# A change to a kernel

A Trainium2 kernel in raw Bass. Each change is traced through the code before it is run; then its result is given, and at the end why.

## The inputs

From the reference program:

~~~python
kernel_name = 'mk_seq_postln_d1_jaxref_r4_5f6fe2'
~~~

The reference program's inputs, by name, type and shape:

~~~text
L0_attn_x: float32 [2, 2048, 256]
L0_attn_Wq: float32 [256, 1024]
L0_attn_Wk: float32 [256, 1024]
L0_attn_Wv: float32 [256, 1024]
L0_attn_Wproj: float32 [1024, 256]
L0_attn_q_rms_w: float32 [64]
L0_attn_k_rms_w: float32 [64]
L0_attn_omega: float32 [16]
L0_attn_u: float32 [16, 64]
L0_ffn_w1_w: float32 [1024, 256]
L0_ffn_w1_s: float32 [1024]
L0_ffn_w2_w: float32 [1024, 256]
L0_ffn_w2_s: float32 [1024]
L0_ffn_h1_w: float32 [1024, 1024]
L0_ffn_h1_s: float32 [1024]
L0_ffn_h2_w: float32 [1024, 1024]
L0_ffn_h2_s: float32 [1024]
L0_ffn_w3_w: float32 [256, 1024]
L0_ffn_w3_s: float32 [256]
~~~

## The kernel

This version passes the check below. Parts that the changes do not touch are left out, as marked.

~~~python
import concourse.bass as bass
from concourse import mybir
from contextlib import ExitStack
F32 = mybir.dt.float32
F32R = mybir.dt.float32r
ACT = mybir.ActivationFunctionType
ALU = mybir.AluOpType
AX = mybir.AxisListType
B, T, C = 2, 2048, 256
H, D = 16, 64
HID = 1024
P = 128
TT = T // P
KC = C // P
QB = 512
NQB = T // QB
TQ = QB // P
NEG = -1.0e30
EPS_RMS, EPS_U, EPS_LN = 1e-5, 1e-6, 1e-5
CQ, CK, CG, CV = 0, D, 2 * D, 2 * D + 1
WCOLS = 3 * D + 2
ONE = WCOLS - 1
R_BIAS, R_SHIFT = D, 96
UNITS = [(qb, kt) for qb in range(NQB) for kt in range(TQ * (qb + 1))]
MAXES = [(qt, kc) for qt in range(TT) for kc in range(qt // TQ + 1)]
NU, NM = len(UNITS), len(MAXES)
LAG = 2
PR = 4
NPJ = TT // 2
# ... lines 30 to 76 stand in the diff
    with ctx:
        def sb(name, shape, dt=F32):
            return ctx.enter_context(nc.sbuf_tensor(name, shape, dt))
        def pb(name):
            return ctx.enter_context(nc.psum_tensor(name, [P, 512], F32))
        def sem(name):
            return ctx.enter_context(nc.semaphore(name))
        ident = sb("ident", [P, P])
# ... lines 85 to 88 left out
        acc = sb("acc", [P, TT, C])
        xt_hi = sb("xt_hi", [P, KC, T], F32R)
        xt_lo = sb("xt_lo", [P, KC, T], F32R)
        w_in = sb("w_in", [P, KC, WCOLS])
# ... lines 93 to 99 stand in the diff
        q_twice = [sb(f"q_twice{i}", [P, T], F32R) for i in range(2)]
        k_ext = [sb(f"k_ext{i}", [P, T], F32R) for i in range(2)]
        q_ext = [sb(f"q_ext{i}", [P, T], F32R) for i in range(2)]
        q_max = [sb(f"q_max{i}", [P, T], F32R) for i in range(2)]
        bias = [sb(f"bias{i}", [P, TT, NQB]) for i in range(2)]
        away = sb("away", [P, TT, NQB])
# ... lines 106 to 110 left out
        wp_in = sb("wp_in", [P, C])
        wp_hi = sb("wp_hi", [P, C], F32R)
        wp_lo = sb("wp_lo", [P, C], F32R)
        sumsq = sb("sumsq", [P, 2, TT])
        mean_sq = sb("mean_sq", [P, 2, TT])
        rs = sb("rs", [P, 2, TT])
        power = sb("power", [P, 2 * TT])
# ... lines 118 to 122 left out
        recip = sb("recip", [P, TQ])
# ... lines 124 to 126 left out
        omega_eff = sb("omega_eff", [P, H])
        slopes = sb("slopes", [P, H])
        u_gate = sb("u_gate", [P, H, D])
        u_norm = sb("u_norm", [P, 2, H])
        half = sb("half", [P, H])
        one = sb("one", [P, KC])
# ... lines 133 to 139 left out
        ps_y = pb("ps_y")
        s_par = sem("s_par")
        s_cg = sem("s_cg")
        s_cv = sem("s_cv")
        s_ce = sem("s_ce")
# ... lines 145 to 151 stand in the diff
        wp_load = sem("wp_load")
        wp_done = sem("wp_done")
        pj_full = sem("pj_full")
        pj_free = sem("pj_free")
        sq_done = sem("sq_done")
        ss_part = sem("ss_part")
        ms_done = sem("ms_done")
        rs_done = sem("rs_done")
        nrm = sem("nrm")
        gate = sem("gate")
        gate_e = sem("gate_e")
        tok_done = sem("tok_done")
        tr_full = sem("tr_full")
        tr_free = sem("tr_free")
        qk_hi = sem("qk_hi")
        dup = [sem(f"dup{i}") for i in range(NQB)]
        mx_full = sem("mx_full")
        mx_free = sem("mx_free")
        nm_done = sem("nm_done")
        st_full = sem("st_full")
        ex_done = sem("ex_done")
        pv_done = sem("pv_done")
        rc_done = sem("rc_done")
        y_done = sem("y_done")
        ym_full = sem("ym_full")
        ym_free = sem("ym_free")
        yt_done = sem("yt_done")
        bn_done = sem("bn_done")
        lnv_done = sem("lnv_done")
# ... lines 181 to 199 stand in the diff
            for w, src in ((rms_in[:, 0, :], q_rms_w), (rms_in[:, 1, :], k_rms_w), (omega_eff[:], omega),
                           (u_gate[:].rearrange("p h d -> p (h d)"), u.rearrange("h d -> (h d)"))):
                sp.dma_start(w, src.partition_broadcast(P)).then_inc(s_par, 16)
            def load_weights(n, h):
                sp.wait_ge(w_done, 1 + 2 * n)
# ... lines 205 to 236 stand in the diff
            def link(ins):
                made[0] += 1
                ins.then_inc(s_cg, 1)
                gp.wait_ge(s_cg, made[0])
            link(nc.gpsimd.memset(ident[:], 0.0))
            link(nc.gpsimd.memset(mask_f[:], 0.0))
            link(nc.gpsimd.memset(k_tok[:], 0.0))
            link(nc.gpsimd.memset(q_tok[:], 0.0))
            link(nc.gpsimd.memset(y_tok[:], 0.0))
            link(nc.gpsimd.memset(power[:], -0.5))
# ... lines 247 to 253 stand in the diff
                link(nc.gpsimd.memset(slopes[:, h:h + 1], 2.0 ** (-0.5 * (h + 1))))
            link(nc.gpsimd.affine_select(out=ident[:], in_=ident[:], compare_op=ALU.not_equal, fill=1.0, base=0,
                                        pattern=[[-1, P]], channel_multiplier=1))
            link(nc.gpsimd.affine_select(out=mask_f[:, 0, :], in_=mask_f[:, 0, :], compare_op=ALU.is_ge, fill=NEG,
# ... lines 258 to 271 left out
                               allow_small_or_imprecise_dtypes=True))
            assert made[0] == GP_CONSTANTS
            gp.wait_ge(s_cv, 2)
# ... lines 275 to 336 stand in the diff
                        off = max(0, kt - TQ * qb) * P
# ... lines 338 to 369 stand in the diff
                e, s, z, p, r = (g[:, i, :] for i in (1, 2, 3, 4, 5))
                link(nc.vector.tensor_scalar(s, e, 2.0, None, ALU.add))
                link(nc.vector.reciprocal(r, s))
# ... lines 373 to 381 left out
            def link(ins):
                count[0] += 1
                ins.then_inc(s_cv, 1)
                dve.wait_ge(s_cv, count[0])
# ... lines 386 to 409 left out
            dve.sem_inc(wg_done, 1)
            dve.sem_inc(ms_done, 1)
            dve.sem_inc(gate, 1)
            dve.sem_inc(tr_free, 1)
            dve.sem_inc(mx_free, 2)
            dve.sem_inc(nm_done, 1)
            dve.sem_inc(y_done, 1)
# ... lines 417 to 474 stand in the diff
                        cols = slice((i // 2) * QB, (i // 2 + 1) * QB)
                        dve.wait_ge(qk_hi, 1 + 2 * NQB * m + i + 1)
                        dst, hi = ((k_split[s][D:P, cols], k_ext[s]), (q_ext[s][0:D, cols], q_max[s]))[i % 2]
                        nc.vector.tensor_tensor(dst, ps_t[0:D, :], hi[0:D, cols].bitcast(F32), ALU.subtract).then_inc(tr_free, 1)
                    if step[0] == "max":
                        v = step[1]
                        qt, kc = MAXES[v]
                        width = min(QB, (qt + 1) * P - kc * QB)
                        dve.wait_ge(mx_full, NM * m + v + 1)
                        if v == 0:
                            dve.wait_ge(nm_done, 1 + NQB * m)
                        nc.vector.tensor_reduce(maxes[:, qt, kc:kc + 1], ps_m[v % 2][:, 0:width], AX.X, ALU.max).then_inc(mx_free, 1)
                    if step[0] == "negmax":
                        qb = step[1]
                        dve.wait_ge(mx_free, 2 + NM * m + group_end(qb))
                        nc.vector.tensor_reduce(neg_max[:, qb * TQ:(qb + 1) * TQ], maxes[:, qb * TQ:(qb + 1) * TQ, 0:qb + 1],
                                                AX.X, ALU.max, negate=True).then_inc(nm_done, 1)
                    if step[0] == "shift":
                        qb = step[1]
                        dve.wait_ge(tr_full, 1 + NTR * m + 2 * NQB + qb + 1)
                        nc.vector.tensor_copy(q_ext[s][R_SHIFT:R_SHIFT + 1, qb * QB:(qb + 1) * QB],
                                              ps_t[R_SHIFT:R_SHIFT + 1, :]).then_inc(tr_free, 1)
                    if step[0] == "divide":
                        qb = step[1]
                        pv = ps_v[:, 0:TQ * (D + 1)].rearrange("p (t c) -> p t c", t=TQ)
                        dve.wait_ge(pv_done, BEFORE + NU * n + len([1 for q, _ in UNITS if q <= qb]))
                        dve.wait_ge(y_done, 1 + NQB * n + qb)
                        nc.vector.reciprocal(recip[:], pv[:, :, D]).then_inc(rc_done, 1)
                        dve.wait_ge(rc_done, NQB * n + qb + 1)
                        nc.vector.tensor_tensor(y_tok[:, qb * TQ:(qb + 1) * TQ, second * D:(second + 1) * D],
                                                pv[:, :, 0:D], recip[:].unsqueeze(2).broadcast_to([P, TQ, D]), ALU.mult).then_inc(y_done, 1)
# ... lines 506 to 537 stand in the diff
            pe.sem_inc(pj_full, 1)
# ... lines 539 to 563 stand in the diff
                        diag = kt >= TQ * qb
                        off = max(0, kt - TQ * qb) * P
# ... lines 566 to 571 stand in the diff
                        k = slice(kt * P, (kt + 1) * P)
                        nc.tensor.matmul(out, k_split[second][:, k], q_twice[second][:, q], start=True, stop=False)
                        last = nc.tensor.matmul(out, k_ext[second][:, k], q_ext[second][:, q], start=False, stop=not diag)
# ... lines 575 to 577 left out
                    if step[0] == "values":
                        u_ = step[1]
                        qb, kt = UNITS[u_]
                        pe.wait_ge(ex_done, BEFORE + NU * n + u_ + 1)
                        if kt == 0:
                            pe.wait_ge(y_done, 1 + NQB * n + qb)
# ... lines 584 to 599 stand in the diff
                                                 [((xt_hi[:, k, tok], xt_lo[:, k, tok]), (w_hi[:, k, :], w_lo[:, k, :]))
                                                  for k in range(KC)])
                        last.then_inc(pj_full, 1)
                    if step[0] == "turn":
                        i = step[1]
                        if i == 0:
                            pe.wait_ge(gate, 1 + GATE * (m + 1))
                        pe.wait_ge(tr_free, 1 + NTR * m + i)
# ... lines 608 to 611 left out
                    if step[0] == "max":
                        v = step[1]
                        qt, kc = MAXES[v]
                        if kc == 0 and qt % TQ == 0:
                            pe.wait_ge(qk_hi, 1 + 2 * NQB * m + 2 * (qt // TQ) + 2)
                        pe.wait_ge(mx_free, 2 + NM * m + v + 1 - 2)
# ... lines 618 to 624 left out
                    if step[0] == "shift":
                        qb = step[1]
                        pe.wait_ge(nm_done, 1 + NQB * m + qb + 1)
                        pe.wait_ge(tr_free, 1 + NTR * m + 2 * NQB + qb)
                        for t in range(TQ):
                            col = neg_max[:, qb * TQ + t:qb * TQ + t + 1]
                            last = nc.tensor.matmul(ps_t[:, t * P:(t + 1) * P], col.broadcast_to([P, P]), ident_r[:],
                                                    start=True, stop=True)
# ... lines 633 to 651 stand in the diff
NT = NTOK // P
STAGES = 4
AR = 4
# ... lines 655 to 657 left out
        last = nc.tensor.matmul(out, a, c, start=i == 0, stop=i == len(terms) - 1)
    return last
def stage_target(item, half, table):
    hi, lo, row, narrow = table[item]
# ... lines 662 to 665 left out
def ffn_up(nc, x1_dram, w1_w, w1_s, w2_w, w2_s, h1_w, h1_s, a_dram):
    ctx = ExitStack()
    with ctx:
        def sb(name, shape, dt=F32):
            return ctx.enter_context(nc.sbuf_tensor(name, shape, dt))
        def pb(name):
            return ctx.enter_context(nc.psum_tensor(name, [P, 512], F32))
        def sem(name):
            return ctx.enter_context(nc.semaphore(name))
        ident = sb("up_ident", [P, P])
# ... lines 676 to 698 left out
        xt_hi = sem("up_xt_hi")
# ... lines 700 to 730 left out
        def _(sp):
# ... lines 732 to 744 left out
        def _(gp):
# ... lines 746 to 750 left out
        def _(act):
# ... lines 752 to 760 left out
            def turn_x(i):
                for e in range(2):
                    act.wait_ge(xt_full, 2 * i + e + 1)
                    nc.scalar.activation(x_hi[:, :, 2 * e * P:2 * (e + 1) * P],
                                         ps_t[e][:].rearrange("p (k t) -> p k t", k=KC), ACT.Copy).then_inc(xt_hi, 1)
# ... lines 766 to 781 left out
        def _(dve):
# ... lines 783 to 792 left out
            def turn_x(i):
                for e in range(2):
                    dve.wait_ge(xt_hi, 2 * i + e + 1)
                    cut = slice(2 * e * P, 2 * (e + 1) * P)
                    nc.vector.tensor_tensor(x_lo[:, :, cut], ps_t[e][:].rearrange("p (k t) -> p k t", k=KC),
                                            x_hi[:, :, cut].bitcast(F32), ALU.subtract).then_inc(xt_free, 1)
# ... lines 799 to 810 left out
        def _(pe):
# ... lines 812 to 821 left out
            def turn_x(i):
                pe.wait_ge(x_load, 16 * (i + 1))
                for e in range(2):
                    pe.wait_ge(xt_free, 2 * i + e + 1)
                    for k in range(KC):
                        for t in range(2):
                            last = nc.tensor.transpose(ps_t[e][:, (2 * k + t) * P:(2 * k + t + 1) * P],
                                                       x_tok[:, 2 * e + t, k * P:(k + 1) * P], ident[:])
                    last.then_inc(xt_full, 1)
# ... lines 831 to 852 left out
def ffn_down(nc, a_dram, x1_dram, h2_w, h2_s, w3_w, w3_s, out):
    ctx = ExitStack()
    with ctx:
        def sb(name, shape, dt=F32):
            return ctx.enter_context(nc.sbuf_tensor(name, shape, dt))
        def pb(name):
            return ctx.enter_context(nc.psum_tensor(name, [P, 512], F32))
        def sem(name):
            return ctx.enter_context(nc.semaphore(name))
        ident = sb("dn_ident", [P, P])
# ... lines 863 to 875 left out
        rs = sb("dn_rs", [P, 2, NT])
        power = sb("dn_power", [P, NT])
# ... lines 878 to 897 left out
        bn_done = sem("dn_bn_done")
        var_done = sem("dn_var_done")
        rs_done = sem("dn_rs_done")
        ln_done = sem("dn_ln_done")
# ... lines 902 to 1083 left out
~~~

## The check

Each version is built for the chip and then run in the instruction-level simulator with its race detector on. The run must end, and the outputs must be finite and agree with the reference within bounds. A version can fail by a data race, a semaphore race, a deadlock, NaN or inf, wrong values, a read of memory that it has not written, or a refusal by the build. The simulator fills memory that was never written with NaN and refuses most reads of bytes that still belong to an earlier tile.

## Change 1, to the kernel above

~~~diff
--- before.py
+++ after.py
@@ -30,47 +30,57 @@
 NTR = 2 * NQB + NQB
 NYM = 3
 NXT = TT // 2
-YMB = NXT + (H // 2) * NQB * NYM
-GATE = 24
+PAIRS = H // 2
+OUTS = NQB * NYM
+GATE = 23
+GP_CONSTANTS = 20 + H + 2
 BEFORE = 2 * NU
-GP_CONSTANTS = 22 + H
 def group_end(qb):
     return sum(1 for qt, _ in MAXES if qt // TQ <= qb)
-def segment_steps(main, prep, second):
-    steps = []
-    prep_at = {}
-    if prep:
-        for j in range(NPJ):
-            prep_at.setdefault(j, []).append(("project", j))
-        prep_at.setdefault(8, []).append(("square",))
-        prep_at.setdefault(11, []).append(("sumsq",))
-        prep_at.setdefault(17, []).append(("normalise",))
-        for i in range(2 * NQB):
-            prep_at.setdefault(19 + i, []).append(("turn", i))
-        v = 0
-        first, last = 22, NU - 1
-        for qb in range(NQB):
-            n = group_end(qb) - v
-            for w in range(n):
-                at = first + (v + w) * (last - first) // (NM - 1)
-                at = max(at, 19 + 2 * qb + 2)
-                prep_at.setdefault(at, []).append(("max", v + w))
-            v += n
-            prep_at.setdefault(at, []).append(("negmax", qb))
-            prep_at.setdefault(min(max(at + 1, 19 + 2 * NQB), NU + 1), []).append(("shift", qb))
-    for u in range(NU + LAG + 1):
-        if main and u < NU:
+def segment_steps(main, turned, projected, more, odd, new_x):
+    extra = []
+    if turned:
+        extra += [(0.0, ("values in",)), (0.0, ("bias",))]
+        extra += [(0.01 + 0.03 * i, ("turn", i)) for i in range(2 * NQB)]
+        last_turn = 0.01 + 0.03 * (2 * NQB - 1)
+        for v, (qt, kc) in enumerate(MAXES):
+            qb = qt // TQ
+            at = max(0.10 + 0.84 * v / (NM - 1), 0.01 + 0.03 * (2 * qb + 1) + 0.02)
+            extra.append((at, ("max", v)))
+            if v + 1 == group_end(qb):
+                extra.append((at, ("negmax", qb)))
+                extra.append((max(at + 0.02, last_turn + 0.02 + 0.001 * qb), ("shift", qb)))
+    if new_x:
+        extra += [(0.005 + 0.028 * j, ("new x", j)) for j in range(NXT)]
+    if projected:
+        extra += [(0.26 + 0.025 * j, ("project", j)) for j in range(NPJ)]
+        extra += [(0.47, ("square",)), (0.56, ("sumsq",)), (0.57, ("power",)), (0.72, ("gate a",)), (0.75, ("gate exp",)),
+                  (0.79, ("gate b",)), (0.86, ("gate c",))]
+    if more:
+        extra += [(0.60, ("weights",))]
+    if main and not odd:
+        extra += [(0.12, ("output weights",))]
+    extra.sort(key=lambda e: e[0])
+    if not main:
+        return [step for _, step in extra]
+    length = [min(TQ, TQ * (qb + 1) - kt) for qb, kt in UNITS]
+    total = sum(length)
+    steps, done, outs = [], 0, []
+    for u in range(NU + LAG):
+        if u < NU:
             steps.append(("scores", u))
-        if main and LAG <= u < NU + LAG:
+            done += length[u]
+        if u >= LAG:
             steps.append(("values", u - LAG))
             qb, kt = UNITS[u - LAG]
             if kt == TQ * (qb + 1) - 1:
                 steps.append(("divide", qb))
-                if second:
-                    for i in range(NYM):
-                        prep_at.setdefault(min(u + 1 + i, NU + LAG), []).append(("out", qb, i))
-        if main or prep:
-            steps.extend(prep_at.get(u, []))
+                if odd:
+                    outs += [(u + 1 + 2 * i, ("out", qb, i)) for i in range(NYM)]
+        while outs and (outs[0][0] <= u or u == NU + LAG - 1):
+            steps.append(outs.pop(0)[1])
+        while extra and (extra[0][0] * total <= done or u == NU + LAG - 1):
+            steps.append(extra.pop(0)[1])
     return steps
 def attention(nc, x, wq, wk, wv, wproj, q_rms_w, k_rms_w, omega, u, x1_dram):
     ctx = ExitStack()
@@ -93,7 +103,9 @@
         w_hi = sb("w_hi", [P, KC, WCOLS], F32R)
         w_lo = sb("w_lo", [P, KC, WCOLS], F32R)
         wg_tmp = sb("wg_tmp", [P, KC, D])
-        raw = [sb(f"raw{i}", [P, TT, WCOLS]) for i in range(2)]
+        raw = sb("raw", [P, TT, WCOLS])
+        values = [sb(f"values{i}", [P, TT, D + 1]) for i in range(2)]
+        x_rows = [sb(f"x_rows{i}", [P, 2, C]) for i in range(2)]
         k_tok = sb("k_tok", [P, TT, P])
         q_tok = sb("q_tok", [P, TT, P])
         k_split = [sb(f"k_split{i}", [P, T], F32R) for i in range(2)]
@@ -145,7 +157,10 @@
         s_pw = sem("s_pw")
         s_const = sem("s_const")
         x_in = sem("x_in")
+        xr_in = [sem(f"xr_in{i}") for i in range(2)]
         w_load = sem("w_load")
+        v_in = sem("v_in")
+        bias_done = sem("bias_done")
         wg_t = sem("wg_t")
         wg_done = sem("wg_done")
         w_done = sem("w_done")
@@ -181,19 +196,42 @@
         lnr_done = sem("lnr_done")
         ln_done = sem("ln_done")
         x1_out = sem("x1_out")
-        def over_heads(eng, segment, begin, end):
-            with eng.Fori(0, B) as b:
-                begin(b)
-                segment(b, None, 0, 0, 0)
-                with eng.Fori(0, H // 2 - 1) as hp:
-                    segment(b, 2 * hp, 2 * hp + 1, 0, hp)
-                    segment(b, 2 * hp + 1, 2 * hp + 2, 1, hp)
-                hp = H // 2 - 1
-                segment(b, 2 * hp, 2 * hp + 1, 0, hp)
-                segment(b, 2 * hp + 1, None, 1, hp)
-                end(b)
-        def steps_of(main, prep, second):
-            return segment_steps(main is not None, prep is not None, second == 1)
+        class Segment:
+            def __init__(self, main, turned, projected, h_projected, w, h_w, slot, pair=0, hp=0, ym=0, yt=0, ym_last=0, new_x=False):
+                self.main, self.turned, self.projected, self.h_projected = main, turned, projected, h_projected
+                self.w, self.h_w, self.slot, self.other = w, h_w, slot, 1 - slot
+                self.pair, self.hp, self.ym, self.yt, self.ym_last, self.new_x = pair, hp, ym, yt, ym_last, new_x
+                self.steps = segment_steps(main is not None, turned is not None, projected is not None,
+                                           w is not None, slot == 1, new_x)
+        def over_heads(eng, begin, segment, end):
+            begin()
+            segment(Segment(None, None, 0, 0, 1, 1, 1))
+            segment(Segment(None, 0, 1, 1, 2, 2, 1))
+            def pair_of(first, hp, batch):
+                g = 2 * (first + hp)
+                ym = NXT * (batch + 1) + OUTS * (first + hp)
+                yt = NXT * (batch + 1) + NQB * (first + hp)
+                h = 2 * hp
+                segment(Segment(g, g + 1, g + 2, h + 2, g + 3, h + 3, 0, first + hp, hp, ym, yt, ym))
+                return g, h, ym, yt
+            for batch in range(B):
+                first = batch * PAIRS
+                with eng.Fori(0, PAIRS - 2) as hp:
+                    g, h, ym, yt = pair_of(first, hp, batch)
+                    segment(Segment(g + 1, g + 2, g + 3, h + 3, g + 4, h + 4, 1, first + hp, hp, ym, yt, ym))
+                hp = PAIRS - 2
+                g, h, ym, yt = pair_of(first, hp, batch)
+                more = batch + 1 < B
+                segment(Segment(g + 1, g + 2, g + 3, h + 3, g + 4 if more else None, 0, 1, first + hp, hp, ym, yt, ym))
+                hp = PAIRS - 1
+                g, ym, yt = g + 2, ym + OUTS, yt + NQB
+                if more:
+                    segment(Segment(g, g + 1, g + 2, 0, g + 3, 1, 0, first + hp, hp, ym + NXT, yt + NXT, ym, new_x=True))
+                    segment(Segment(g + 1, g + 2, g + 3, 1, g + 4, 2, 1, first + hp, hp, ym + NXT, yt + NXT, ym))
+                else:
+                    segment(Segment(g, g + 1, None, 0, None, 0, 0, first + hp, hp, ym, yt, ym))
+                    segment(Segment(g + 1, None, None, 0, None, 0, 1, first + hp, hp, ym, yt, ym))
+                end(batch)
         block = ctx.enter_context(nc.Block())
         @block.sync
         def _(sp):
@@ -205,32 +243,46 @@
                 for dst, src in ((CQ, wq), (CK, wk), (CV, wv)):
                     sp.dma_start(w_in[:, :, dst:dst + D],
                                  src[:, bass.ds(h * D, D)].rearrange("(k p) d -> p k d", p=P)).then_inc(w_load, 16)
-            def begin(b):
-                sp.wait_ge(x1_out, 16 * b + 1)
-                sp.dma_start(acc[:], x[bass.ds(b * T, T), :].rearrange("(t p) c -> p t c", p=P)).then_inc(x_in, 16)
-            def segment(b, main, prep, second, hp):
-                if prep is not None:
-                    n = b * H + prep
-                    load_weights(n, prep)
-                if second == 0 and main is not None:
-                    pair = b * (H // 2) + hp
-                    sp.wait_ge(wp_done, 1 + 2 * pair)
-                    sp.dma_start(wp_in[:], wproj[bass.ds(hp * P, P), :]).then_inc(wp_load, 16)
-                if prep is not None:
-                    s = (1 - second) if main is not None else 0
-                    for qc in range(NQB):
+            def load_x_rows(batch, ym, j):
+                if j >= 2:
+                    sp.wait_ge(ym_full, 1 + ym + j - 1)
+                row = batch * T + 2 * j * P
+                sp.dma_start(x_rows[j % 2][:], x[row:row + 2 * P, :].rearrange("(t p) c -> p t c", p=P)).then_inc(xr_in[j % 2], 16)
+            def load_acc(batch):
+                sp.dma_start(acc[:], x[batch * T:(batch + 1) * T, :].rearrange("(t p) c -> p t c", p=P)).then_inc(x_in, 16)
+            def begin():
+                load_weights(0, 0)
+                for j in range(NXT):
+                    load_x_rows(0, 0, j)
+                load_acc(0)
+            def segment(sg):
+                if sg.main is not None and sg.slot == 0:
+                    sp.wait_ge(wp_done, 1 + 2 * sg.pair)
+                    sp.dma_start(wp_in[:], wproj[bass.ds(sg.hp * P, P), :]).then_inc(wp_load, 16)
+                if sg.new_x:
+                    for j in range(2):
+                        load_x_rows(1, sg.ym - NXT, j)
+                for qc in range(NQB):
+                    if sg.turned is not None:
+                        n, s = sg.turned, sg.other
                         cols = slice(qc * QB, (qc + 1) * QB)
                         sp.wait_ge(qk_hi, 1 + 2 * NQB * n + 2 * qc + 1)
                         sp.dma_start(k_split[s][0:D, cols].bitcast(F32), k_ext[s][0:D, cols].bitcast(F32)).then_inc(dup[qc], 16)
                         sp.wait_ge(qk_hi, 1 + 2 * NQB * n + 2 * qc + 2)
                         sp.dma_start(q_twice[s][0:D, cols].bitcast(F32), q_max[s][0:D, cols].bitcast(F32)).then_inc(dup[qc], 16)
                         sp.dma_start(q_twice[s][D:P, cols].bitcast(F32), q_max[s][0:D, cols].bitcast(F32)).then_inc(dup[qc], 16)
-            def end(b):
-                sp.wait_ge(ln_done, b + 1)
-                sp.dma_start(x1_dram[bass.ds(b * T, T), :].rearrange("(t p) c -> p t c", p=P), acc[:]).then_inc(x1_out, 16)
-            sp.sem_inc(x1_out, 1)
-            over_heads(sp, segment, begin, end)
-            sp.wait_ge(x1_out, 16 * B + 1)
+                    if sg.new_x and qc < NQB - 1:
+                        for j in range(2):
+                            load_x_rows(1, sg.ym - NXT, 2 + 2 * qc + j)
+                if sg.w is not None:
+                    load_weights(sg.w, sg.h_w)
+            def end(batch):
+                sp.wait_ge(ln_done, batch + 1)
+                sp.dma_start(x1_dram[batch * T:(batch + 1) * T, :].rearrange("(t p) c -> p t c", p=P), acc[:]).then_inc(x1_out, 16)
+                sp.wait_ge(x1_out, 16 * (batch + 1))
+                if batch + 1 < B:
+                    load_acc(batch + 1)
+            over_heads(sp, begin, segment, end)
         @block.gpsimd
         def _(gp):
             made = [0]
@@ -247,7 +299,7 @@
             link(nc.gpsimd.memset(half[:], 0.5))
             link(nc.gpsimd.memset(one[:], 1.0))
             for i in range(2):
-                link(nc.gpsimd.memset(raw[i][:, :, ONE:ONE + 1], 1.0))
+                link(nc.gpsimd.memset(values[i][:, :, D:D + 1], 1.0))
             link(nc.gpsimd.memset(w_in[:, :, CG:CG + 1], 0.0))
             link(nc.gpsimd.memset(w_in[:, :, ONE:ONE + 1], 0.0))
             for h in range(H):
@@ -275,62 +327,67 @@
             nc.gpsimd.tensor_tensor(u_norm[:, 1, :], u_norm[:, 0, :], half[:], ALU.pow).then_inc(s_pw, 1)
             gp.sem_inc(w_done, 1)
             gp.sem_inc(wp_done, 1)
-            def begin(b):
-                pass
-            def segment(b, main, prep, second, hp):
-                for step in steps_of(main, prep, second):
-                    if step == ("project", 0):
-                        n = b * H + prep
-                        gp.wait_ge(w_load, 48 * (n + 1))
-                        gp.wait_ge(wg_done, n + 2)
-                        gp.wait_ge(pj_full, 1 + NPJ * n)
-                        nc.gpsimd.tensor_tensor(w_hi[:], w_in[:], one[:].unsqueeze(2).broadcast_to([P, KC, WCOLS]), ALU.mult).then_inc(w_done, 1)
-                        gp.wait_ge(w_done, 1 + 2 * n + 1)
-                        nc.gpsimd.tensor_tensor(w_lo[:], w_in[:], w_hi[:].bitcast(F32), ALU.subtract).then_inc(w_done, 1)
+            def split_weights(n):
+                gp.wait_ge(w_load, 48 * (n + 1))
+                gp.wait_ge(wg_done, n + 2)
+                gp.wait_ge(pj_full, 1 + NPJ * n)
+                nc.gpsimd.tensor_tensor(w_hi[:], w_in[:], one[:].unsqueeze(2).broadcast_to([P, KC, WCOLS]), ALU.mult).then_inc(w_done, 1)
+                gp.wait_ge(w_done, 1 + 2 * n + 1)
+                nc.gpsimd.tensor_tensor(w_lo[:], w_in[:], w_hi[:].bitcast(F32), ALU.subtract).then_inc(w_done, 1)
+            def begin():
+                split_weights(0)
+            def segment(sg):
+                for step in sg.steps:
+                    if step[0] == "weights":
+                        split_weights(sg.w)
+                    if step[0] == "values in":
+                        n = sg.turned
+                        gp.wait_ge(pj_free, 1 + NPJ * (n + 1))
+                        gp.wait_ge(pv_done, BEFORE + NU * (n - 1))
+                        nc.gpsimd.tensor_tensor(values[sg.other][:, :, 0:D], raw[:, :, CV:CV + D],
+                                                one[:, 0:1].unsqueeze(2).broadcast_to([P, TT, D]), ALU.mult).then_inc(v_in, 1)
                     if step[0] == "square":
-                        s = (1 - second) if main is not None else 0
-                        n = b * H + prep
+                        n = sg.projected
                         gp.wait_ge(pj_free, 1 + NPJ * (n + 1))
-                        gp.wait_ge(tr_free, 1 + NTR * n)
-                        nc.gpsimd.tensor_tensor(k_tok[:, :, 0:D], raw[s][:, :, CK:CK + D],
-                                                raw[s][:, :, CK:CK + D], ALU.mult)
-                        nc.gpsimd.tensor_tensor(q_tok[:, :, 0:D], raw[s][:, :, CQ:CQ + D],
-                                                raw[s][:, :, CQ:CQ + D], ALU.mult).then_inc(sq_done, 1)
-                    if step[0] == "sumsq":
-                        n = b * H + prep
+                        if sg.turned is not None:
+                            gp.wait_ge(tr_free, 1 + NTR * sg.turned + 2 * NQB)
+                        nc.gpsimd.tensor_tensor(k_tok[:, :, 0:D], raw[:, :, CK:CK + D], raw[:, :, CK:CK + D], ALU.mult)
+                        nc.gpsimd.tensor_tensor(q_tok[:, :, 0:D], raw[:, :, CQ:CQ + D], raw[:, :, CQ:CQ + D], ALU.mult).then_inc(sq_done, 1)
+                    if step[0] == "power":
+                        n = sg.projected
                         gp.wait_ge(ms_done, n + 2)
                         nc.gpsimd.tensor_tensor(rs[:].rearrange("p a t -> p (a t)"),
                                                 mean_sq[:].rearrange("p a t -> p (a t)"), power[:],
                                                 ALU.pow).then_inc(rs_done, 1)
-                    if step == ("scores", 2) and second == 0:
-                        pair = b * (H // 2) + hp
-                        gp.wait_ge(wp_load, 16 * (pair + 1))
-                        gp.wait_ge(ym_full, 1 + YMB * b + NXT + NQB * NYM * hp)
+                    if step[0] == "output weights":
+                        gp.wait_ge(wp_load, 16 * (sg.pair + 1))
+                        gp.wait_ge(ym_full, 1 + sg.ym_last)
                         nc.gpsimd.tensor_tensor(wp_hi[:], wp_in[:], one[:, 0:1].broadcast_to([P, C]), ALU.mult).then_inc(wp_done, 1)
-                        gp.wait_ge(wp_done, 1 + 2 * pair + 1)
+                        gp.wait_ge(wp_done, 1 + 2 * sg.pair + 1)
                         nc.gpsimd.tensor_tensor(wp_lo[:], wp_in[:], wp_hi[:].bitcast(F32), ALU.subtract).then_inc(wp_done, 1)
-            def end(b):
-                gp.wait_ge(lnv_done, b + 1)
+            def end(batch):
+                gp.wait_ge(lnv_done, batch + 1)
                 nc.gpsimd.tensor_tensor(ln_rs[:], ln_rs[:], power[:, 0:TT], ALU.pow).then_inc(lnr_done, 1)
-            over_heads(gp, segment, begin, end)
+            over_heads(gp, begin, segment, end)
         @block.scalar
         def _(act):
             nc.scalar.preload_act_table(ACT.Exp)
             act.wait_ge(s_cv, 4)
             nc.scalar.activation(g[:, 1, :], g[:, 0, :], ACT.Exp).then_inc(s_ce, 1)
             act.sem_inc(pj_free, 1)
+            act.sem_inc(v_in, 1)
             act.sem_inc(qk_hi, 1)
             act.sem_inc(ex_done, BEFORE)
-            def begin(b):
+            def turn_x(j, ym):
+                act.wait_ge(ym_full, 1 + ym + j + 1)
+                nc.scalar.activation(xt_hi[:, :, j * 2 * P:(j + 1) * 2 * P],
+                                     ps_y[:].rearrange("p (k t) -> p k t", k=KC), ACT.Copy).then_inc(yt_done, 1)
+            def begin():
                 for j in range(NXT):
-                    act.wait_ge(ym_full, 1 + YMB * b + j + 1)
-                    nc.scalar.activation(xt_hi[:, :, j * 2 * P:(j + 1) * 2 * P],
-                                         ps_y[:].rearrange("p (k t) -> p k t", k=KC), ACT.Copy).then_inc(yt_done, 1)
-            def segment(b, main, prep, second, hp):
-                n = None if main is None else b * H + main
-                m = None if prep is None else b * H + prep
-                sp_ = (1 - second) if main is not None else 0
-                for step in steps_of(main, prep, second):
+                    turn_x(j, 0)
+            def segment(sg):
+                n, slot = sg.main, sg.slot
+                for step in sg.steps:
                     if step[0] == "scores":
                         u_ = step[1]
                         qb, kt = UNITS[u_]
@@ -338,32 +395,32 @@
                         act.wait_ge(st_full, NU * n + u_ + 1)
                         act.wait_ge(pv_done, BEFORE + NU * n + u_ + 1 - PR)
                         nc.scalar.activation(exps[:, u_ % PR, off:QB], ps_s[u_ % 2][:, off:QB], ACT.Exp,
-                                             bias=bias[second][:, kt, qb:qb + 1]).then_inc(ex_done, 1)
+                                             bias=bias[slot][:, kt, qb:qb + 1]).then_inc(ex_done, 1)
+                    if step[0] == "new x":
+                        turn_x(step[1], sg.ym - NXT)
                     if step[0] == "project":
-                        j = step[1]
+                        m, j = sg.projected, step[1]
                         act.wait_ge(pj_full, 1 + NPJ * m + j + 1)
                         if j == 0:
-                            act.wait_ge(pv_done, BEFORE + NU * (m - 1))
-                        nc.scalar.activation(raw[sp_][:, 2 * j:2 * j + 2, 0:ONE],
+                            act.wait_ge(gate, 1 + GATE * m)
+                            act.wait_ge(v_in, 1 + m)
+                        nc.scalar.activation(raw[:, 2 * j:2 * j + 2, 0:ONE],
                                              ps_p[:, 0:2 * WCOLS].rearrange("p (t c) -> p t c", t=2)[:, :, 0:ONE],
                                              ACT.Copy).then_inc(pj_free, 1)
-                    if step[0] == "normalise":
-                        act.wait_ge(gate, 1 + GATE * m + 3)
+                    if step[0] == "gate exp":
+                        act.wait_ge(gate, 1 + GATE * sg.projected + 3)
                         nc.scalar.activation(g[:, 1, :], g[:, 0, :], ACT.Exp).then_inc(gate_e, 1)
                     if step[0] == "turn":
-                        i = step[1]
+                        m, i = sg.turned, step[1]
                         cols = slice((i // 2) * QB, (i // 2 + 1) * QB)
-                        dst = (k_ext, q_max)[i % 2][sp_]
+                        dst = (k_ext, q_max)[i % 2][sg.other]
                         act.wait_ge(tr_full, 1 + NTR * m + i + 1)
                         nc.scalar.activation(dst[:, cols], ps_t[:], ACT.Copy).then_inc(qk_hi, 1)
                     if step[0] == "out" and step[2] == 0:
                         qb = step[1]
-                        act.wait_ge(ym_full, 1 + YMB * b + NXT + NQB * NYM * hp + NYM * qb + 1)
+                        act.wait_ge(ym_full, 1 + sg.ym + NYM * qb + 1)
                         nc.scalar.activation(yt_hi[:], ps_y[:], ACT.Copy).then_inc(yt_done, 1)
-            def end(b):
-                pass
-            over_heads(act, segment, begin, end)
-        YTB = NXT + (H // 2) * NQB
+            over_heads(act, begin, segment, lambda batch: None)
         @block.vector
         def _(dve):
             def softplus(link, x_ap, out_ap):
@@ -417,58 +474,67 @@
             dve.sem_inc(ym_free, 1)
             dve.sem_inc(nrm, 1)
             dve.wait_ge(s_const, 1)
-            def begin(b):
+            def turn_x(j, yt):
+                dve.wait_ge(yt_done, yt + j + 1)
+                cols = slice(j * 2 * P, (j + 1) * 2 * P)
+                nc.vector.tensor_tensor(xt_lo[:, :, cols], ps_y[:].rearrange("p (k t) -> p k t", k=KC),
+                                        xt_hi[:, :, cols].bitcast(F32), ALU.subtract).then_inc(ym_free, 1)
+            def gate_weights(n, h):
+                dve.wait_ge(w_load, 48 * (n + 1))
+                dve.wait_ge(wg_done, n + 1)
+                nc.vector.tensor_tensor(wg_tmp[:], w_in[:, :, CK:CK + D],
+                                        u_gate[:, bass.ds(h, 1), :].broadcast_to([P, KC, D]), ALU.mult).then_inc(wg_t, 1)
+                dve.wait_ge(wg_t, n + 1)
+                nc.vector.tensor_reduce(w_in[:, :, CG:CG + 1], wg_tmp[:], AX.X, ALU.add).then_inc(wg_done, 1)
+            def begin():
+                gate_weights(0, 0)
                 for j in range(NXT):
-                    dve.wait_ge(yt_done, YTB * b + j + 1)
-                    cols = slice(j * 2 * P, (j + 1) * 2 * P)
-                    nc.vector.tensor_tensor(xt_lo[:, :, cols], ps_y[:].rearrange("p (k t) -> p k t", k=KC),
-                                            xt_hi[:, :, cols].bitcast(F32), ALU.subtract).then_inc(ym_free, 1)
-            def segment(b, main, prep, second, hp):
-                n = None if main is None else b * H + main
-                m = None if prep is None else b * H + prep
-                s = (1 - second) if main is not None else 0
-                for step in steps_of(main, prep, second):
-                    if step == ("project", 0):
-                        dve.wait_ge(w_load, 48 * (m + 1))
-                        dve.wait_ge(wg_done, m + 1)
-                        nc.vector.tensor_tensor(wg_tmp[:], w_in[:, :, CK:CK + D],
-                                                u_gate[:, bass.ds(prep, 1), :].broadcast_to([P, KC, D]), ALU.mult).then_inc(wg_t, 1)
-                        dve.wait_ge(wg_t, m + 1)
-                        nc.vector.tensor_reduce(w_in[:, :, CG:CG + 1], wg_tmp[:], AX.X, ALU.add).then_inc(wg_done, 1)
+                    turn_x(j, 0)
+            def segment(sg):
+                n, second = sg.main, sg.slot
+                m, s = sg.turned, sg.other
+                gcount = [0]
+                def glink(ins):
+                    gcount[0] += 1
+                    ins.then_inc(gate, 1)
+                    dve.wait_ge(gate, 1 + GATE * sg.projected + gcount[0])
+                for step in sg.steps:
+                    if step[0] == "weights":
+                        gate_weights(sg.w, sg.h_w)
+                    if step[0] == "new x":
+                        turn_x(step[1], sg.yt - NXT)
+                    if step[0] == "bias":
+                        dve.wait_ge(gate, 1 + GATE * (m + 1))
+                        dve.wait_ge(ex_done, BEFORE + NU * (m - 1))
+                        nc.vector.tensor_tensor(bias[s][:], away[:], k_tok[:, :, R_BIAS:R_BIAS + 1].broadcast_to([P, TT, NQB]),
+                                                ALU.mult).then_inc(bias_done, 1)
                     if step[0] == "sumsq":
-                        dve.wait_ge(sq_done, m + 1)
+                        dve.wait_ge(sq_done, sg.projected + 1)
                         nc.vector.tensor_reduce(sumsq[:, 0, :], k_tok[:, :, 0:D], AX.X, ALU.add)
                         nc.vector.tensor_reduce(sumsq[:, 1, :], q_tok[:, :, 0:D], AX.X, ALU.add).then_inc(ss_part, 1)
-                        dve.wait_ge(ss_part, m + 1)
+                        dve.wait_ge(ss_part, sg.projected + 1)
                         nc.vector.tensor_scalar(mean_sq[:], sumsq[:], 1.0 / D, EPS_RMS, ALU.mult, ALU.add).then_inc(ms_done, 1)
-                    if step[0] == "normalise":
-                        dve.wait_ge(rs_done, m + 1)
-                        gcount = [0]
-                        def glink(ins):
-                            gcount[0] += 1
-                            ins.then_inc(gate, 1)
-                            dve.wait_ge(gate, 1 + GATE * m + gcount[0])
-                        glink(nc.vector.tensor_tensor(q_tok[:, :, 0:D], raw[s][:, :, CQ:CQ + D],
+                    if step[0] == "gate a":
+                        dve.wait_ge(rs_done, sg.projected + 1)
+                        glink(nc.vector.tensor_tensor(q_tok[:, :, 0:D], raw[:, :, CQ:CQ + D],
                                                       rs[:, 1, :].unsqueeze(2).broadcast_to([P, TT, D]), ALU.mult))
-                        glink(nc.vector.tensor_tensor(g[:, 6, :], raw[s][:, :, CG], rs[:, 0, :], ALU.mult))
+                        glink(nc.vector.tensor_tensor(g[:, 6, :], raw[:, :, CG], rs[:, 0, :], ALU.mult))
                         glink(nc.vector.scalar_tensor_tensor(g[:, 0, :], g[:, 6, :], -1.0, g[:, 6, :], ALU.mult, ALU.min))
-                        glink(nc.vector.tensor_tensor(k_tok[:, :, 0:D], raw[s][:, :, CK:CK + D],
+                    if step[0] == "gate b":
+                        glink(nc.vector.tensor_tensor(k_tok[:, :, 0:D], raw[:, :, CK:CK + D],
                                                       rs[:, 0, :].unsqueeze(2).broadcast_to([P, TT, D]), ALU.mult))
                         glink(nc.vector.tensor_tensor(q_tok[:, :, 0:D], q_tok[:, :, 0:D],
                                                       qk_w[:].unsqueeze(1).broadcast_to([P, TT, D]), ALU.mult))
-                        dve.wait_ge(gate_e, m + 1)
+                    if step[0] == "gate c":
+                        dve.wait_ge(gate_e, sg.projected + 1)
                         softplus(glink, g[:, 6, :], g[:, 7, :])
                         c, jc = k_tok[:, :, R_BIAS], k_tok[:, :, R_BIAS + 2]
-                        glink(nc.vector.tensor_scalar(c, g[:, 7, :], omega_eff[:, bass.ds(prep, 1)], None, ALU.mult))
+                        glink(nc.vector.tensor_scalar(c, g[:, 7, :], omega_eff[:, bass.ds(sg.h_projected, 1)], None, ALU.mult))
                         glink(nc.vector.tensor_tensor(jc, c, key_no[:], ALU.mult))
                         nc.vector.tensor_copy(c_hi[:], c)
                         glink(nc.vector.tensor_copy(jc_hi[:], jc))
-                        dve.wait_ge(ex_done, BEFORE + NU * (m - 1))
-                        nc.vector.tensor_tensor(bias[s][:], away[:], c.unsqueeze(2).broadcast_to([P, TT, NQB]), ALU.mult)
                         nc.vector.tensor_tensor(k_tok[:, :, R_BIAS + 1], c, c_hi[:].bitcast(F32), ALU.subtract)
                         glink(nc.vector.tensor_tensor(k_tok[:, :, R_BIAS + 3], jc, jc_hi[:].bitcast(F32), ALU.subtract))
-                        while gcount[0] < GATE:
-                            glink(nc.vector.tensor_copy(g[:, 9, 0:1], g[:, 7, 0:1]))
                         assert gcount[0] == GATE
                     if step[0] == "turn":
                         i = step[1]
@@ -506,32 +572,34 @@
                     if step[0] == "out":
                         qb, i = step[1], step[2]
                         if i == 0:
-                            dve.wait_ge(yt_done, YTB * b + NXT + NQB * hp + qb + 1)
+                            dve.wait_ge(yt_done, sg.yt + qb + 1)
                             nc.vector.tensor_tensor(yt_lo[:], ps_y[:], yt_hi[:].bitcast(F32), ALU.subtract).then_inc(ym_free, 1)
                         else:
                             t0 = qb * TQ + 2 * (i - 1)
-                            dve.wait_ge(ym_full, 1 + YMB * b + NXT + NQB * NYM * hp + NYM * qb + i + 1)
+                            if qb == 0 and i == 1:
+                                dve.wait_ge(x_in, 16)
+                            dve.wait_ge(ym_full, 1 + sg.ym + NYM * qb + i + 1)
                             nc.vector.tensor_tensor(acc[:, t0:t0 + 2, :], acc[:, t0:t0 + 2, :],
                                                     ps_y[:].rearrange("p (t c) -> p t c", t=2), ALU.add).then_inc(ym_free, 1)
-            def end(b):
-                dve.wait_ge(ym_free, 1 + YMB * (b + 1))
+            def end(batch):
+                dve.wait_ge(ym_free, 1 + NXT * B + OUTS * PAIRS * (batch + 1))
                 for t in range(TT):
                     last = nc.vector.bn_stats(stats[:, t, :], acc[:, t, :])
                 last.then_inc(bn_done, 1)
-                dve.wait_ge(bn_done, 2 * b + 1)
-                nc.vector.memset(recip[:], 1.0)
+                dve.wait_ge(bn_done, 2 * batch + 1)
                 for t in range(TT):
                     last = nc.vector.bn_aggr(mean_var[:, t, :], stats[:, t, :])
                 last.then_inc(bn_done, 1)
-                dve.wait_ge(bn_done, 2 * b + 2)
+                dve.wait_ge(bn_done, 2 * batch + 2)
                 nc.vector.tensor_scalar(ln_rs[:], mean_var[:, :, 1], EPS_LN, None, ALU.add).then_inc(lnv_done, 1)
-                dve.wait_ge(lnr_done, b + 1)
+                dve.wait_ge(lnr_done, batch + 1)
                 for t in range(TT):
                     last = nc.vector.tensor_scalar(acc[:, t, :], acc[:, t, :], mean_var[:, t, 0:1], ln_rs[:, t:t + 1],
                                                    ALU.subtract, ALU.mult)
                 last.then_inc(ln_done, 1)
-                dve.wait_ge(ln_done, b + 1)
-            over_heads(dve, segment, begin, end)
+                if batch + 1 < B:
+                    dve.wait_ge(x_in, 16 * (batch + 2))
+            over_heads(dve, begin, segment, end)
         @block.tensor
         def _(pe):
             pe.wait_ge(s_const, 1)
@@ -539,25 +607,28 @@
             pe.sem_inc(tr_full, 1)
             pe.sem_inc(ym_full, 1)
             pe.sem_inc(pv_done, BEFORE)
-            def begin(b):
-                pe.wait_ge(x_in, 16 * (b + 1))
+            def turn_x(j, ym, batch):
+                pe.wait_ge(xr_in[j % 2], 16 * (NXT // 2 * batch + j // 2 + 1))
+                pe.wait_ge(ym_free, 1 + ym + j)
+                for k in range(KC):
+                    for t in range(2):
+                        last = nc.tensor.transpose(ps_y[:, (2 * k + t) * P:(2 * k + t + 1) * P],
+                                                   x_rows[j % 2][:, t, k * P:(k + 1) * P], ident[:])
+                last.then_inc(ym_full, 1)
+            def begin():
                 for j in range(NXT):
-                    pe.wait_ge(ym_free, 1 + YMB * b + j)
-                    for k in range(KC):
-                        for t in range(2):
-                            last = nc.tensor.transpose(ps_y[:, (2 * k + t) * P:(2 * k + t + 1) * P],
-                                                       acc[:, 2 * j + t, k * P:(k + 1) * P], ident[:])
-                    last.then_inc(ym_full, 1)
+                    turn_x(j, 0, 0)
             def split_product(out, pairs):
                 terms = [(a, c) for (ah, al), (ch, cl) in pairs for a, c in ((ah, ch), (ah, cl), (al, ch))]
                 for i, (a, c) in enumerate(terms):
                     last = nc.tensor.matmul(out, a, c, start=i == 0, stop=i == len(terms) - 1)
                 return last
-            def segment(b, main, prep, second, hp):
-                n = None if main is None else b * H + main
-                m = None if prep is None else b * H + prep
-                s = (1 - second) if main is not None else 0
-                for step in steps_of(main, prep, second):
+            def segment(sg):
+                n, second = sg.main, sg.slot
+                m, s = sg.turned, sg.other
+                for step in sg.steps:
+                    if step[0] == "new x":
+                        turn_x(step[1], sg.ym - NXT, 1)
                     if step[0] == "scores":
                         u_ = step[1]
                         qb, kt = UNITS[u_]
@@ -566,6 +637,9 @@
                         if kt == 0:
                             pe.wait_ge(tr_free, 1 + NTR * n + 2 * NQB + qb + 1)
                             pe.wait_ge(dup[qb], 48 * (n + 1))
+                        if u_ == 0:
+                            pe.wait_ge(v_in, 1 + n + 1)
+                            pe.wait_ge(bias_done, n + 1)
                         pe.wait_ge(ex_done, BEFORE + NU * n + u_ + 1 - 2)
                         out = ps_s[u_ % 2][:, off:QB]
                         q = slice(qb * QB + off, (qb + 1) * QB)
@@ -584,16 +658,18 @@
                         for t in range(max(0, kt - TQ * qb), TQ):
                             last = nc.tensor.matmul(ps_v[:, t * (D + 1):(t + 1) * (D + 1)],
                                                     exps[:, u_ % PR, t * P:(t + 1) * P],
-                                                    raw[second][:, kt, CV:CV + D + 1],
+                                                    values[second][:, kt, :],
                                                     start=(kt == 0 and t == 0), stop=(kt == TQ * qb + t),
                                                     skip_group_check=True)
                         last.then_inc(pv_done, 1)
                     if step[0] == "project":
-                        j = step[1]
+                        j, p = step[1], sg.projected
                         if j == 0:
-                            pe.wait_ge(w_done, 1 + 2 * (m + 1))
-                            pe.wait_ge(ym_free, 1 + YMB * b + NXT)
-                        pe.wait_ge(pj_free, 1 + NPJ * m + j)
+                            pe.wait_ge(w_done, 1 + 2 * (p + 1))
+                            pe.wait_ge(ym_free, 1 + NXT)
+                            if sg.new_x:
+                                pe.wait_ge(ym_free, 1 + sg.ym)
+                        pe.wait_ge(pj_free, 1 + NPJ * p + j)
                         for t in range(2):
                             tok = slice((2 * j + t) * P, (2 * j + t + 1) * P)
                             last = split_product(ps_p[:, t * WCOLS:(t + 1) * WCOLS],
@@ -633,19 +709,19 @@
                         last.then_inc(tr_full, 1)
                     if step[0] == "out":
                         qb, i = step[1], step[2]
-                        pe.wait_ge(ym_free, 1 + YMB * b + NXT + NQB * NYM * hp + NYM * qb + i)
+                        pe.wait_ge(ym_free, 1 + sg.ym + NYM * qb + i)
                         if i == 0:
                             pe.wait_ge(y_done, 1 + NQB * n + qb + 1)
                             for t in range(TQ):
                                 last = nc.tensor.transpose(ps_y[:, t * P:(t + 1) * P], y_tok[:, qb * TQ + t, :], ident[:])
                         else:
                             if qb == 0:
-                                pe.wait_ge(wp_done, 1 + 2 * (b * (H // 2) + hp + 1))
+                                pe.wait_ge(wp_done, 1 + 2 * (sg.pair + 1))
                             for t in range(2):
                                 tok = slice((2 * (i - 1) + t) * P, (2 * (i - 1) + t + 1) * P)
                                 last = split_product(ps_y[:, t * C:(t + 1) * C], [((yt_hi[:, tok], yt_lo[:, tok]), (wp_hi[:], wp_lo[:]))])
                         last.then_inc(ym_full, 1)
-            over_heads(pe, segment, begin, lambda b: None)
+            over_heads(pe, begin, segment, lambda batch: None)
 NTOK = 512
 NBLK = B * T // NTOK
 OC = HID // P
~~~

### Trace

1. The diff in order.
 - Constants and `segment_steps`: `GATE` 24→23, `GP_CONSTANTS` rewritten, `PAIRS`, `OUTS`; steps are placed by fraction of score work, and a three-stage pipeline (main, turned, projected) replaces main/prep.
 - Buffers: one `raw`, two `values`, two `x_rows`. Semaphores: `xr_in[2]`, `v_in`, `bias_done`.
 - `Segment`/`over_heads`: batches unrolled, prologue of two segments.
 - sync: `load_x_rows`, `load_acc`, dup DMAs before `load_weights`, `x1_out` without its initial 1.
 - gpsimd: `split_weights`, "values in", "square", "power", "output weights".
 - scalar: "new x", "project", "gate exp", "turn".
 - vector: `gate_weights`, "bias", gate a/b/c, "out", `end`.
 - tensor: `turn_x`, waits on `v_in`/`bias_done`, `values` as moving operand.

2. Space. One `raw` removed is 16·194·4 = 12416 bytes. Added: `values` 2·16·65·4 = 8320 and `x_rows` 2·2·256·4 = 4096, together 12416. The change is zero. `GP_CONSTANTS` is still 22+H, and the memset count is unchanged.

3. `GATE`. Gate a has 3 links, gate b 2, gate c's own lines 4, plus softplus. 23 needs softplus to link 14 times; the passing code bounds it by 15 through its padding loop. The remaining softplus lines are left out, so the assert cannot be checked from print.

4. Head numbering. Prologue: projected 0 with w=1; then turned 0, projected 1, w=2. hp=0: (0,1,2,w 3), (1,2,3,w 4). hp=6 of batch 0: (12,13,14,w 15), (13,14,15,w 16 with h_w 0). hp=7: (14,15,16,w 17), (15,16,17,w 18). Batch 1 starts at (16,17,18,w 19). The end is (30,31), (31). Slots alternate, with turned going to `other`. Consistent.

5. `values` and `raw`. Is `raw` overwritten early? Scalar waits `gate` ≥ 1+23m and `v_in` ≥ 1+m; after heads 0..m-1 are copied, `v_in` is 1+m. "values in" waits `pv_done` ≥ BEFORE+NU*(n-1), so head n-2 has left that slot. Tensor waits `v_in` ≥ n+2 at `u_ == 0`. The ones column is set by `memset(values[i][:, :, D:D + 1], 1.0)`. GpSimd touches only SBUF here. Closed.

6. `bias`. DVE waits `ex_done` ≥ BEFORE+NU*(m-1), covering the old reader; tensor waits `bias_done` ≥ n+1, and scalar follows through `st_full`. One in-order engine makes all the increments. Closed.

7. `k_tok`/`q_tok`. "square" at 0.47 waits `tr_free` ≥ 1+12·turned+8, after all eight turns. Gate c's write of `R_BIAS` follows the bias read on DVE and follows the turns through `qk_hi`. Closed.

8. `x_rows`, `ps_y`, `xt`. Load j waits `ym_full` ≥ ym+j, so transposes 0..j-2 are done and buffer j%2 is free. `xr_in[j%2]` counts 16·(4·batch+j//2+1). For batch 1, j=0,1 follow `wp_done` ≥ 15, itself behind earlier `ym_full` values. `ym_free` at `end(0)`: 1+16+96 from 8 begin, 8 new x and 96 outs; matches. `xt_hi` is rewritten after PE transposes that follow project 15. Closed.

9. Sync deadlock in the new-x segment? x2 is loaded after turns 0 and 1 (0.01, 0.04), and PE needs it at 0.061. x4 follows turn 3 (0.10) and is needed at 0.117; x6 follows turn 5 (0.16), needed at 0.173. No cycle.

10. `acc`. DVE waits `x_in` ≥ 16 before the first add; sync waits `ln_done`, stores, waits `x1_out`, reloads; DVE waits `x_in` ≥ 32. Closed.

11. `dup`. Each head puts three DMAs of 16 on `dup[qc]`, and the only printed wait is PE's `if kt == 0: ... pe.wait_ge(dup[qb], 48 * (n + 1))`. Can head n+1's DMAs be issued before PE has passed head n's wait?
 Score lengths: qb0 gives 10, qb1 26, qb2 42, qb3 58, total 136. Cumulative `done`: u3 10, u4 14, u5 18, u6 22, u7 26, u8 30. Turn i needs (0.01+0.03i)·136: turn 2 9.52, turn 3 13.6, turn 4 17.68, turn 5 21.76, turn 6 25.84, turn 7 29.92. They come after u3, u4, u5, u6, u7 and u8.
 The waits on `dup[qb]` stand at u = 0, 4, 12, 24.
 So turn 6 of head n+1 releases a `dup[3]` DMA after u7, while PE waits for head n's `dup[3]` only at u24. For qc=2 it is after u5 against u12; for qc=1 after u3 against u4. Only qc=0 is safe: its turn 0 follows the wait at u0.

12. Does anything else order head n's DMAs before these? Sync waits only `qk_hi`, `w_done`, `wp_done` and `ym_full` before issuing; none of these follows from PE's wait for head n's `dup[3]` DMAs. `qk_hi` comes from scalar through `tr_full`, and PE has not yet waited on `dup[3]` at u7. The "max" steps need only `qk_hi`. Sharing the sync queue is no substitute: the Trainium skill's DMA page says completion is not FIFO per issuing engine, and that two DMAs in flight on one semaphore can fill each other's count.
 Example, n=0: `dup[3]` ≥ 48 should mean three DMAs of head 0. With head 1's three also in flight before u24, the count alone does not show that 48 means head 0's.

13. The old schedule was free of this: turns stood at 19+i, so `dup[3]` was reissued after u25, past the wait at u24; `dup[2]` after u23, past u12. The overlap comes from the moved turns.

14. Remaining weights. `load_weights(n)` waits `w_done` ≥ 1+2n; `split_weights(n)` waits `wg_done` n+2 and `pj_full` 1+8n. `wp_in` waits 1+2·pair. No fault.

15. Weighing. The buffer and pipeline counts hold. The fault met first is `dup[1..3]`: increments of two heads' DMAs can meet one wait. In time the old DMAs probably land long before, so values would likely be right, but the ordering is absent on every schedule and a race detector is expected to report it as a semaphore race. The remaining doubts are the unseen softplus count and how strictly the detector treats DMAs of one queue.

Verdict before the run: it fails with a semaphore race (chance of passing: 24 in 100).

### Result

The version failed with a semaphore race.

~~~text
SemaphoreRace: SP (I-533) increments semaphore 131:dup1 from 1488 to 1504 and is not ordered after PE (I-15438)'s wait for it >= 1488, which can be met by SP (I-511) (incremented it to 1456), SP (I-513) (incremented it to 1472), SP (I-514) (incremented it to 1488) and also by SP (I-513) (incremented it to 1472), SP (I-514) (incremented it to 1488) and this update: on hardware the wait may pass after either.
~~~

## Trying a fix

Step 11 found this fault, for `dup[1]` to `dup[3]`. In the message, PE's wait for 1488 = 48·31 belongs to head 30, and SP's update to 1504 is head 31's first `dup1` DMA. PE must take all four waits at `u_ == 0`, before its turn 0.

~~~diff
--- before.py
+++ after.py
@@ -637,6 +637,7 @@
                         if kt == 0:
                             pe.wait_ge(tr_free, 1 + NTR * n + 2 * NQB + qb + 1)
-                            pe.wait_ge(dup[qb], 48 * (n + 1))
                         if u_ == 0:
+                            for ready in dup:
+                                pe.wait_ge(ready, 48 * (n + 1))
                             pe.wait_ge(v_in, 1 + n + 1)
                             pe.wait_ge(bias_done, n + 1)
~~~

Every increment for head n+1 follows PE's turn 0 through `tr_full` and `qk_hi`, so it now follows all four waits for head n. Those waits need DMAs that SP issues in the previous segment, on turns that PE has already passed, so no cycle arises. Counts and space stay as they are. The build got past the `GATE` assertion. The main risk is another race in the new pipeline that this message hid. Chance of passing: 82 in 100.

The patched version passed the check.

The run confirms that taking all four `dup` waits at `u_ == 0` clears the race; the patched version was not run on a chip. It is a cure: head n+1's increments now follow head n's waits. Head n's DMAs for `dup[1]`, `dup[2]` and `dup[3]` may no longer be in flight during its units 0 to 3, 0 to 11 and 0 to 23. "PE must take all four waits at `u_ == 0`" is too strong: waits before turns 2, 4 and 6 would also order them.

## Why change 1 failed

The rule is on the Trainium skill's DMA page: two DMAs in flight that share a semaphore can fill each other's count, with stale reads seen on trn2. Before the change the turns stood at 19+i, so the first release for `dup[1]`, at turn 2, came after unit 21, past the wait at unit 4. On hardware PE's wait could pass early and its matmuls read stale operands; this version was not run on a chip.

The trace in hindsight. The forecast before the first run was right, by the right cause. Steps 11 to 13 decided it; 11 and 13 hold, and so does the finding of step 12 for head 30, whose wait the message names. Step 12 is false in "Sync waits only `qk_hi`, `w_done`, `wp_done` and `ym_full`": `end` also waits `ln_done` and `x1_out`. Neither follows the next head's `dup` wait, so the finding stands for head 30. Step 12 is also false in "The "max" steps need only `qk_hi`": PE's `max` step also waits `mx_free`, but no `mx_free` increment that it can wait for follows a `dup` wait that PE takes only later, so the finding stands here too. Step 12 took head 0 as its example, while the message names a late head. For the earlier heads sync issues a weight load behind the `dup` DMAs, and DVE waits for it on `w_load` before the gate steps that the next head's turn 0 waits for; the segment that turns head 30 has `w` None, so there is no such load, which is likely why only this head was reported. Step 3 rested on left-out softplus lines; reaching the simulator settles that the `GATE` assert held. Doubt over same-queue DMAs is settled too: the checker reported the fault although every increment it names comes from SP. The patched version passed, so no further fault hid behind this one in the check.

To carry over. When a change moves producers earlier in a software pipeline, place each DMA's release against the consumer's wait for the previous round on the same semaphore. The release is safe if it is ordered after that wait, or after the increments that the wait counts. If neither holds, sharing the issuing queue does not keep the counts apart.
